# Reordering the attention steps after step 7: earlier transpose, context and split work, with the feed-forward square sums, squares and gelu moved within the step

A Trainium2 kernel in raw Bass, reviewed for correctness before it was run.

## The reference

~~~python
import numpy as np
import jax
import jax.numpy as jnp
def _softmax(x, axis=-1):
    return jax.nn.softmax(x, axis=axis)
def _gelu(x):
    return jax.nn.gelu(x, approximate=True)
def _silu(x):
    return jax.nn.silu(x)
def _sigmoid(x):
    return jax.nn.sigmoid(x)
def _layernorm(x, axis=-1, eps=1e-05):
    m = jnp.mean(x, axis=axis, keepdims=True)
    v = jnp.var(x, axis=axis, keepdims=True)
    return (x - m) / jnp.sqrt(v + eps)
def _scatter_add(tgt, idx, src, axis=0):
    return tgt.at[idx].add(src)
def _segment_sum(src, seg, n):
    return jax.ops.segment_sum(src, seg, n)
kernel_name = 'mk_seq_postln_d1_jaxref_r8_fb465f'
def setup_inputs(seed: int=0):
    np.random.seed(seed)
    _w = jnp.asarray
    def _L0_attn_setup():
        import jax, jax.numpy as jnp
        import numpy as np
        HEADS = 16
        DIM_HEAD = 64
        HEIGHT = 16
        KERNEL = 5
        DILATION = 1
        ALPHA = 32 ** 2
        def stable_softmax(t, axis=-1, alpha=ALPHA):
            t = t / alpha
            t = t - jax.lax.stop_gradient(jnp.max(t, axis=axis, keepdims=True))
            return jax.nn.softmax(t * alpha, axis=axis)
        key = jax.random.key(seed)
        ks = jax.random.split(key, 5)
        b, n, dim = (4, 4097, 128)
        inner = HEADS * DIM_HEAD
        x = jax.random.normal(ks[0], (b, n, dim), dtype=jnp.float32)
        w_qkv = jax.random.normal(ks[1], (dim, 3 * inner), dtype=jnp.float32) * dim ** (-0.5)
        w_out = jax.random.normal(ks[2], (inner, dim), dtype=jnp.float32) * inner ** (-0.5)
        b_out = jax.random.normal(ks[3], (dim,), dtype=jnp.float32) * 0.02
        w_th = jax.random.normal(ks[4], (HEADS, HEADS), dtype=jnp.float32) * HEADS ** (-0.5)
        return {'x': x, 'w_qkv': w_qkv, 'w_out': w_out, 'b_out': b_out, 'w_th': w_th}
    _L0_attn_in = _L0_attn_setup()
    def _L0_ffn_setup():
        import jax, jax.numpy as jnp
        import numpy as np
        EPS = 1e-08
        def _ternary_linear(x, w):
            alpha = jnp.mean(jnp.abs(w))
            w_t = jnp.sign(w) * (jnp.abs(w) > 0.5 * alpha).astype(w.dtype)
            w_q = w + jax.lax.stop_gradient(w_t - w)
            d = x.shape[-1]
            rms = jnp.sqrt(jnp.sum(x * x, axis=-1, keepdims=True)) / jnp.sqrt(jnp.asarray(d, x.dtype))
            x_norm = x / (rms + EPS)
            return jnp.einsum('bsd,fd->bsf', x_norm, w_q)
        key = jax.random.key(seed)
        k1, k2, k3 = jax.random.split(key, 3)
        d_model, d_ff = (128, 512)
        B, S = (4, 512)
        x = jax.random.normal(k1, (B, S, d_model), dtype=jnp.float32)
        w_up = jax.random.normal(k2, (d_ff, d_model), dtype=jnp.float32) * 0.02
        w_down = jax.random.normal(k3, (d_model, d_ff), dtype=jnp.float32) * 0.02
        return {'x': x, 'w_up': w_up, 'w_down': w_down}
    _L0_ffn_in = _L0_ffn_setup()
    _d = {'L0_attn_x': _L0_attn_in['x'], 'L0_attn_w_qkv': _L0_attn_in['w_qkv'], 'L0_attn_w_out': _L0_attn_in['w_out'], 'L0_attn_b_out': _L0_attn_in['b_out'], 'L0_attn_w_th': _L0_attn_in['w_th'], 'L0_ffn_w_up': _L0_ffn_in['w_up'], 'L0_ffn_w_down': _L0_ffn_in['w_down']}
    _x0 = _d['L0_attn_x']
    _d['L0_attn_x'] = jax.random.normal(jax.random.fold_in(jax.random.key(seed), 1), (2, 1024, 128), dtype=_x0.dtype)
    del _x0
    return _d
def reference(L0_attn_x, L0_attn_w_qkv, L0_attn_w_out, L0_attn_b_out, L0_attn_w_th, L0_ffn_w_up, L0_ffn_w_down):
    def _L0_attn_ref(x, w_qkv, w_out, b_out, w_th):
        import jax, jax.numpy as jnp
        import numpy as np
        HEADS = 16
        DIM_HEAD = 64
        HEIGHT = 16
        KERNEL = 5
        DILATION = 1
        ALPHA = 32 ** 2
        def stable_softmax(t, axis=-1, alpha=ALPHA):
            t = t / alpha
            t = t - jax.lax.stop_gradient(jnp.max(t, axis=axis, keepdims=True))
            return jax.nn.softmax(t * alpha, axis=axis)
        b, n, dim = x.shape
        h, d = (HEADS, DIM_HEAD)
        height, K, dil = (HEIGHT, KERNEL, DILATION)
        pad = dil * (K - 1) // 2
        scale = d ** (-0.5)
        kernel_numel = K * height
        seq_pad = -(n - 1) % height
        xp = jnp.pad(x, ((0, 0), (0, seq_pad), (0, 0))) if seq_pad > 0 else x
        qkv = xp @ w_qkv
        q, k, v = jnp.split(qkv, 3, axis=-1)
        if n == 1:
            return v @ w_out + b_out
        out_bos = v[:, :1]
        def to_heads(t):
            return t.reshape(b, -1, h, d).transpose(0, 2, 1, 3)
        q, k, v = map(to_heads, (q, k, v))
        q = q * scale
        k_bos, k = (k[:, :, 0], k[:, :, 1:])
        v_bos, v = (v[:, :, 0], v[:, :, 1:])
        q = q[:, :, 1:]
        X = q.shape[2] // height
        k = k.reshape(b, h, X, height, d)
        v = v.reshape(b, h, X, height, d)
        kp = jnp.pad(k, ((0, 0), (0, 0), (pad, pad), (0, 0), (0, 0)))
        vp = jnp.pad(v, ((0, 0), (0, 0), (pad, pad), (0, 0), (0, 0)))
        idx = jnp.arange(X)[:, None] + jnp.arange(K)[None, :] * dil
        kw = kp[:, :, idx].reshape(b, h, X, kernel_numel, d)
        vw = vp[:, :, idx].reshape(b, h, X, kernel_numel, d)
        kb = jnp.broadcast_to(k_bos[:, :, None, None, :], (b, h, X, 1, d))
        vb = jnp.broadcast_to(v_bos[:, :, None, None, :], (b, h, X, 1, d))
        kw = jnp.concatenate([kb, kw], axis=3)
        vw = jnp.concatenate([vb, vw], axis=3)
        qw = q.reshape(b, h, X, height, d)
        sim = jnp.einsum('bhnid,bhnjd->bhnij', qw, kw)
        seq_len = X * height
        q_range = jnp.arange(seq_len).reshape(X, height)
        k_range = jnp.pad(jnp.arange(seq_len).reshape(X, height), ((pad, pad), (0, 0)), constant_values=seq_len)
        kr = k_range[idx].reshape(X, kernel_numel)
        mask = q_range[:, :, None] < kr[:, None, :]
        mask = jnp.pad(mask, ((0, 0), (0, 0), (1, 0)), constant_values=False)
        mask_value = -jnp.finfo(sim.dtype).max
        sim = jnp.where(mask[None, None], mask_value, sim)
        attn = stable_softmax(sim, axis=-1)
        attn = jnp.einsum('gh,bhnij->bgnij', w_th, attn)
        out = jnp.einsum('bhnij,bhnjd->bhnid', attn, vw)
        out = out.transpose(0, 2, 3, 1, 4).reshape(b, X * height, h * d)
        out = jnp.concatenate([out_bos, out], axis=1)
        return (out @ w_out + b_out)[:, :n]
    def _L0_ffn_ref(x, w_up, w_down):
        import jax, jax.numpy as jnp
        import numpy as np
        EPS = 1e-08
        def _ternary_linear(x, w):
            alpha = jnp.mean(jnp.abs(w))
            w_t = jnp.sign(w) * (jnp.abs(w) > 0.5 * alpha).astype(w.dtype)
            w_q = w + jax.lax.stop_gradient(w_t - w)
            d = x.shape[-1]
            rms = jnp.sqrt(jnp.sum(x * x, axis=-1, keepdims=True)) / jnp.sqrt(jnp.asarray(d, x.dtype))
            x_norm = x / (rms + EPS)
            return jnp.einsum('bsd,fd->bsf', x_norm, w_q)
        h = jax.nn.gelu(_ternary_linear(x, w_up), approximate=False)
        return _ternary_linear(h, w_down)
    x = L0_attn_x
    x = _layernorm(x + _L0_attn_ref(x, L0_attn_w_qkv, L0_attn_w_out, L0_attn_b_out, L0_attn_w_th), axis=-1)
    x = _layernorm(x + _L0_ffn_ref(x, L0_ffn_w_up, L0_ffn_w_down), axis=-1)
    return x
_drawn_inputs = setup_inputs
def setup_inputs(seed=0):
    import zlib
    import numpy as np
    out = dict(_drawn_inputs(seed))
    spreads = {}
    factors = {'L0_attn_b_out': 2.782}
    for name, (base, spread) in spreads.items():
        noise = np.random.default_rng([zlib.crc32(name.encode()), seed]).standard_normal(out[name].shape)
        drawn = base * np.exp(spread * noise) if base else spread * noise
        out[name] = jnp.asarray(drawn.astype(out[name].dtype))
    for name, factor in factors.items():
        out[name] = (out[name] * factor).astype(out[name].dtype)
    return out
~~~

## The kernel before

This version passed the check below.

Parts that the change does not touch are left out, as marked.

~~~python
import concourse.bass as bass
from concourse import mybir
from contextlib import ExitStack
F32 = mybir.dt.float32
F32R = mybir.dt.float32r
BF16 = mybir.dt.bfloat16
ALU = mybir.AluOpType
ACT = mybir.ActivationFunctionType
AX = mybir.AxisListType
RADD = bass.bass_isa.ReduceOp.add
B, N, D = 2, 1024, 128
H, DH = 16, 64
INNER = H * DH
FF = 512
P = 128
BLK = 16
SEG = BLK + 1
WIN = 3 * SEG - 1
PITCH = 64
IL = 8
ITER_TOK = 512
ITERS = B * N // ITER_TOK
IBLK = ITER_TOK // BLK
CHUNK = 256
CBLK = CHUNK // BLK
CPAIR = CBLK // 2
STEP_BLK = 4
SLOTS = IBLK // STEP_BLK
TILES = 2 * STEP_BLK
NEG = -float(2.0 ** 100)
LEAD = 2 * BLK
SCALE = float(DH) ** -0.5
EPS_LN, EPS_RMS = 1e-5, 1e-8
TPI = ITER_TOK // P
CT = CHUNK // P
CHUNKS = B * N // CHUNK
STEPS = CHUNKS * 4
LAG = 2
O_LAG = 7
NT = B * N // P
FT = FF // P
def attention_ffn(nc, x, w_qkv, w_out, b_out, w_th, w_up, w_down, out, pt_rows):
    ctx = ExitStack()
    with ctx:
        def sb(name, shape, dt=F32):
            return ctx.enter_context(nc.sbuf_tensor(name, shape, dt))
        def sem(name):
            return ctx.enter_context(nc.semaphore(name))
        ident = sb("ident", [P, P])
        sel = sb("sel", [P, P], BF16)
        mask = sb("mask", [P, TILES * WIN], BF16)
        sel8 = sb("sel8", [P, IL])
        wth8 = sb("wth8", [P, H])
        kron = sb("kron", [P, P])
        zrow = sb("zrow", [LEAD, P])
# ... lines 56 to 95 left out
        with ExitStack() as prep:
            def pb(name, shape, dt=F32):
                return prep.enter_context(nc.sbuf_tensor(name, shape, dt))
            wT = pb("wT", [P, 24, P])
            w_sb = [pb(f"w_sb{i}", [P, INNER]) for i in range(2)]
            PT = pb("PT", [P, H, P])
# ... lines 102 to 104 left out
            R = pb("R", [P, H, P])
# ... lines 106 to 108 left out
        with ExitStack() as last:
            high5 = last.enter_context(nc.sbuf_tensor("gTh5", [P, FT, CHUNK], F32R))
            low5 = last.enter_context(nc.sbuf_tensor("gTl5", [P, FT, CHUNK], F32R))
            gT.append(last.enter_context(nc.sbuf_tensor("gT6", [P, FT, CHUNK], F32)))
            gTh.append(last.enter_context(nc.sbuf_tensor("gTh6", [P, FT, CHUNK], F32R)))
            gTl.append(last.enter_context(nc.sbuf_tensor("gTl6", [P, FT, CHUNK], F32R)))
            gT.append(last.enter_context(nc.sbuf_tensor("gT5", [P, FT, CHUNK], F32)))
            gTh.append(high5)
            gTl.append(low5)
            gsq = last.enter_context(nc.sbuf_tensor("gsq", [P, FT, CHUNK], F32))
            for n in range(6, 8):
                x1n.append(last.enter_context(nc.sbuf_tensor(f"x1n{n}", [P, CT, P], F32)))
                y2.append(last.enter_context(nc.sbuf_tensor(f"y2_{n}", [P, CT, P], F32)))
        with ExitStack() as attention:
            def ab(name, shape, dt=F32):
                return attention.enter_context(nc.sbuf_tensor(name, shape, dt))
# ... lines 125 to 128 left out
            AT = ab("AT", [P, 2, 512], F32R)
            Yb = [ab(f"Yb{i}", [P, CHUNK // IL, P]) for i in range(2)]
            E = [ab(f"E{i}", [P, TILES, PITCH]) for i in range(2)]
# ... lines 132 to 134 left out
        bank = [ctx.enter_context(nc.psum_tensor(f"bank{i}", [P, 512], F32)) for i in range(8)]
        S_BANK, F_BANK, Y_BANK, T_BANK, C_BANK, O_BANK = 0, [1, 3], [2, 3], 4, [5, 6], 7
# ... lines 137 to 146 left out
        MASKS = 1 + 4 + 2
# ... lines 148 to 151 left out
        s_T, s_ATh, s_ATl = map(sem, ("s_T", "s_ATh", "s_ATl"))
        s_C, s_CTh, s_CTl = map(sem, ("s_C", "s_CTh", "s_CTl"))
        s_O = sem("s_O")
        s_xr = [sem("s_xr"), sem("s_xr_last")]
# ... lines 156 to 165 left out
        FILLS = [("w", 0, 2, "A"), ("w", 2, 4, "D"), ("x", 0, 0, "AD"), ("w", 1, 3, "A"), ("w", 3, 5, "D"),
                 ("g", 0, 6, "AD"), ("g", 1, 7, "AD"), ("g", 2, 1, "AD"), ("g", 3, 4, "AD")]
        BETWEEN = [[("x", 1, 6, "AD"), ("w", 4, 5, "A")],
# ... lines 169 to 171 left out
        IN_STEP = [[("v0", 0, 7, "D")],
# ... lines 173 to 178 left out
        ALLF = FILLS + sum(BETWEEN, []) + sum(IN_STEP, [])
# ... lines 180 to 183 left out
        def bank_free(eng, kind, i):
            n = fill_no(kind, i) - 1
            for before in reversed(ALLF[:n]):
                if before[2] == ALLF[n][2]:
# ... lines 188 to 191 left out
                    return
        def need(eng, semaphore, count):
            if count > 0:
                eng.wait_ge(semaphore, count)
        def pieces(I, par):
            n = 0
            for q in range(2):
                for a in range(3):
                    s0 = 1 + (I % 2) * ITER_TOK + par * CHUNK + BLK * (q + a - 2)
                    n += 2 if s0 < 1 or s0 + CHUNK > N else 1
            n += (I % 2 and par) + 2 * (I % 2 == 0 and par == 0)
            return n
        def landed(c):
            return 16 * sum(pieces(*divmod(d, 2)) for d in range(c + 1))
        def row_parts(n):
            return 4 if n % 4 == 3 else 1
        def rows_done(n):
            return 16 * sum(row_parts(m) for m in range(n + 1))
        def own(n):
            return n - 4 if n >= CHUNKS - 2 else n % 2
        def stored(n):
            return 16 * sum(row_parts(m) for m in range(n + 1) if own(m) == own(n))
        def o_parts(s):
            if s < 28:
                return [divmod(s - O_LAG, 4)] if s >= O_LAG else []
            return {28: [(5, 1), (5, 2)], 29: [(5, 3)], 30: [(6, 0)], 31: []}[s]
        FIRST = [11 + 4 * n for n in range(5)] + [30]
        def ffn(s):
            return [(n, s - first) for n, first in enumerate(FIRST) if -1 <= s - first < (9, 9, 9, 9, 5, 1)[n]]
        UP_BANK = {5: (0, 2), 6: (0, 2), 7: (6, 5)}
        AT_BANK = {7: 5}
        XT_BANK = {5: 4, 7: 5}
        DN_BANK = {5: 4, 6: 3, 7: 0}
        def up_bank(n, t):
            return bank[UP_BANK.get(n, F_BANK)[t]]
        def at_bank(n):
            return bank[AT_BANK.get(n, F_BANK[1])]
        def xt_bank(n):
            return bank[XT_BANK.get(n, F_BANK[1])]
        def dn_bank(n):
            return bank[DN_BANK.get(n, F_BANK[0])]
        def ss_bank(n):
            return bank[O_BANK] if n >= 5 else dn_bank(n)
        def c_bank(s, q):
            return bank[(0, 2)[q] if s == 30 else C_BANK[q]]
        def y_bank(s, b):
            return Y_BANK[b if s == 0 else 0]
        def squared(n):
            return gT[0] if n < 4 else gT[2] if n % 2 else gsq
        def gset(n):
            return {5: 2, 6: 1}.get(n, 0)
        def heads(i):
            return [8 * (i // 2) + i % 2 + 2 * k for k in range(4)]
        def pair(b):
            return heads(b // 2)[2 * (b % 2):2 * (b % 2) + 2]
        def Y_first(b):
            a, c = pair(b)
            return Yb[0][:, :, :].rearrange("p t (h i) -> p h t i", i=IL)[:, a:c + 1:2]
        def Y_out(b, chunk_par, h0):
            return Yb[chunk_par][:, :, IL * h0:IL * h0 + 2 * IL].rearrange("p t (h i) -> p h t i", i=IL)
# ... lines 252 to 260 left out
        def _(sp):
# ... lines 262 to 277 left out
            def window(I, par):
                b = I // 2
                for q in range(2):
                    for a in range(3):
# ... lines 282 to 286 left out
                        elif s0 + CHUNK > N:
# ... lines 288 to 292 left out
                            first, last = 0, CPAIR - 1
                        else:
                            first, last = 0, CPAIR
                        src = x[b, s0 + 2 * BLK * first:s0 + 2 * BLK * last, :].rearrange("(m s) c -> s m c", s=2 * BLK)
                        sp.dma_start(raw[own, first:last, :], src[0:BLK]).then_inc(s_raw, 16)
                    if I % 2 == 0 and par == 0:
                        row = 64 * q + BLK
                        sp.dma_start(raw[row:row + SEG + 1:SEG, :, :],
                                     x[b, 0, :].unsqueeze(0).unsqueeze(1).broadcast_to([2, CPAIR, P])).then_inc(s_raw, 16)
            for i in range(2):
                sp.dma_start(w_ff[:, i, :].rearrange("p (t d) -> p t d", t=FT) if i == 0 else w_ff[:, 1, :],
                             w_up.rearrange("(t p) d -> p t d", p=P) if i == 0 else w_down).then_inc(s_wff, 16)
            sp.wait_ge(s_zero, 1)
            sp.wait_ge(s_raw0, 1)
# ... lines 307 to 318 left out
            def residual_rows(n):
                if n < CHUNKS - 1:
                    need(sp, f_res, n)
                else:
                    sp.wait_ge(s_xwl, CHUNKS)
                b, t0 = n // 4, 1 + n % 4 * CHUNK
                if n % 4 < 3:
                    sp.dma_start(xr[n == 7][:, :, :], x[b, t0:t0 + CHUNK, :].rearrange("(m p) c -> p m c", p=P)).then_inc(s_xr[n == 7], 16)
                else:
                    sp.dma_start(xr[n == 7][:, 0, :], x[b, t0:t0 + P, :]).then_inc(s_xr[n == 7], 16)
                    sp.dma_start(xr[n == 7][0:112, 1, :], x[b, t0 + P:t0 + P + 112, :]).then_inc(s_xr[n == 7], 16)
                    sp.dma_start(xr[n == 7][112:P - 1, 1, :], x[b, t0 + P + 112:N, :]).then_inc(s_xr[n == 7], 16)
                    sp.dma_start(xr[n == 7][P - 1:P, 1, :], x[b, 0:1, :]).then_inc(s_xr[n == 7], 16)
            def store(n):
# ... lines 333 to 335 left out
                if n % 4 < 3:
                    sp.dma_start(flat[t0:t0 + CHUNK, :].rearrange("(m p) c -> p m c", p=P), y2[own(n)][:, :, :]).then_inc(f_store[own(n)], 16)
                else:
                    sp.dma_start(flat[t0:t0 + P, :], y2[own(n)][:, 0, :]).then_inc(f_store[own(n)], 16)
                    sp.dma_start(flat[t0 + P:t0 + P + 112, :], y2[own(n)][0:112, 1, :]).then_inc(f_store[own(n)], 16)
# ... lines 341 to 453 left out
        def _(act):
# ... lines 455 to 462 left out
            def fills(fs):
                for kind, i, bk, who in fs:
# ... lines 465 to 478 left out
                    elif kind == "m":
                        o = Mh[:, :, 32 * i:32 * i + 32].rearrange("p h (a b) -> p a h b", b=IL)
                        copy(o, bank[bk][:, :].rearrange("p (a h b) -> p a h b", a=4, b=IL)).then_inc(s_eva, 1)
                    elif kind == "t" and i == 0:
                        copy(wuT[:, :], bank[bk][:, :]).then_inc(s_eva, 1)
                    elif kind == "t":
                        copy(wdT[:, :, :], bank[bk][:, :].rearrange("p (t c) -> p t c", t=4)).then_inc(s_eva, 1)
            fills(FILLS)
            for b in range(8):
# ... lines 488 to 491 left out
                if b == 3:
                    act.wait_ge(s_evd, read_no("D", "x", 0))
                    copy(xT17[:, 0, 2:IBLK + 2, 0:BLK], bank[0][:, :].rearrange("p (u s) -> p u s", s=BLK))
                    copy(xT17[:, 1, 0:2, 0:BLK], bank[0][:, 512 - LEAD:512].rearrange("p (u s) -> p u s", s=BLK)).then_inc(s_keys, 1)
            def ct_hi(s):
                if s % 4 == 0:
                    need(act, s_O, s // 4 - 1)
                for q in range(2):
                    act.wait_ge(s_C, 2 * s + 1 + q)
                    copy(ct_view(CTh[s // 4 % 2], s % 4, q), c_view(s, q)).then_inc(s_CTh, 1)
            def at_hi(s):
                act.wait_ge(s_T, s + 1)
                copy(AT[:, 0, :], bank[T_BANK][:, :]).then_inc(s_ATh, 1)
            def y_out(s, b):
                if s < STEPS - 4:
                    if s % 4 == 0 and b == 0:
                        need(act, s_S, s)
                    part = 8 + 2 * s + b
                    act.wait_ge(s_Y, part + 1)
                    copy(Y_out(b, part // 8 % 2, 2 * (part % 8)),
                         bank[y_bank(s, b)][:, :].rearrange("p (h t i) -> p h t i", h=2, i=IL)).then_inc(s_Ye, 1)
            def stage(n):
                need(act, f_aT, n)
                add_bias = lambda o, i: nc.scalar.activation(o, i, ACT.Identity, bias=b_sb[:, 0:1])
                if n % 4 < 3:
                    act.wait_ge(s_O, n + 1)
                    add_bias(attnS[:, :], bank[O_BANK][:, 0:CHUNK]).then_inc(f_stage, 1)
                else:
                    add_bias(attnS[:, CHUNK - 1:CHUNK], bosT[:, n // 4:n // 4 + 1])
                    act.wait_ge(s_O, n + 1)
                    add_bias(attnS[:, 0:CHUNK - 1], bank[O_BANK][:, 0:CHUNK - 1]).then_inc(f_stage, 1)
            def x1_hi(n):
                act.wait_ge(f_xT, n + 1)
                need(act, f_up, 2 * n)
                copy(x1Th[:, :], xt_bank(n)[:, 0:CHUNK]).then_inc(f_xTh, 1)
            def gelu(n, t):
                act.wait_ge(f_up, 2 * n + t + 1)
                if n < 5:
                    need(act, f_ss, n)
                elif n == 7:
                    act.wait_ge(f_gl, 10)
                nc.scalar.activation(gT[gset(n)][:, 2 * t:2 * t + 2, :], up_bank(n, t)[:, :].rearrange("p (f c) -> p f c", f=2),
                                     ACT.Gelu).then_inc(f_gelu, 1)
            def hidden_high(n, t):
                act.wait_ge(f_gelu, 2 * n + t + 1)
                need(act, f_dn, {5: 0, 6: 0, 7: 5}.get(n, n))
                o = slice(2 * t, 2 * t + 2)
                copy(gTh[gset(n)][:, o, :], gT[gset(n)][:, o, :]).then_inc(f_gh, 1)
            def squares(n, t):
                act.wait_ge(f_gelu, 2 * n + t + 1)
                o = slice(2 * t, 2 * t + 2)
# ... lines 543 to 548 left out
                nc.scalar.activation(squared(n)[:, o, :], gT[gset(n)][:, o, :], ACT.Square).then_inc(f_sum, 1)
            def down_out(n):
                act.wait_ge(f_dn, n + 1)
                need(act, f_back, n)
                copy(dS[:, :], dn_bank(n)[:, 0:CHUNK]).then_inc(f_dS, 1)
            def result(n):
                act.wait_ge(f_shift2, n + 1)
                for i in range(CT):
                    nc.scalar.activation(y2[own(n)][:, i, :], y2[own(n)][:, i, :], ACT.Identity, scale=rstd2[n % 2][:, i:i + 1],
                                         bias=shift2[n % 2][:, i:i + 1]).then_inc(f_out, 1)
            for s in range(STEPS):
                if s == LAG + 1:
                    act.wait_ge(s_pt, 32)
                if s == FIRST[0] - 1:
                    act.wait_ge(s_small, 32)
                if s > LAG:
                    ct_hi(s - LAG - 1)
                if 0 < s < O_LAG:
                    y_out(s, 0)
                if s >= LAG:
                    at_hi(s - LAG)
                if s == 0 or s >= O_LAG:
                    y_out(s, 0)
                if s < O_LAG:
                    y_out(s, 1)
                e = E[s % 2][:, :, 0:WIN]
                act.wait_ge(s_sub, s + 1)
                nc.scalar.activation(e, e, ACT.Exp).then_inc(s_exp, 1)
                if s >= O_LAG:
                    y_out(s, 1)
                if s < len(IN_STEP):
                    fills(IN_STEP[s])
                for n, k in ffn(s):
                    if k == -1:
                        stage(n)
                for n, k in ffn(s):
                    if k == 4 and n < 4:
                        down_out(n)
                        squares(n, 0)
                        squares(n, 1)
                    if k == 1:
                        x1_hi(n)
                    if k == 3 and n < 4:
                        hidden_high(n, 0)
                        hidden_high(n, 1)
                    if k == 2 and n < 4:
                        gelu(n, 0)
                        gelu(n, 1)
                    if k == 8 and n < 3:
                        result(n)
            at_hi(30)
            ct_hi(29)
            gelu(4, 0)
            at_hi(31)
            ct_hi(30)
            gelu(4, 1)
            ct_hi(31)
            x1_hi(5)
            stage(6)
            hidden_high(4, 0)
            hidden_high(4, 1)
            squares(4, 0)
            squares(4, 1)
            gelu(5, 0)
            gelu(5, 1)
            hidden_high(5, 0)
            hidden_high(5, 1)
            result(3)
            x1_hi(6)
            squares(5, 0)
            stage(7)
            gelu(6, 0)
            gelu(6, 1)
            hidden_high(6, 0)
            hidden_high(6, 1)
            down_out(4)
            squares(5, 1)
            down_out(5)
            squares(6, 0)
            squares(6, 1)
            x1_hi(7)
            down_out(6)
            gelu(7, 0)
            hidden_high(7, 0)
            gelu(7, 1)
            hidden_high(7, 1)
            squares(7, 0)
            squares(7, 1)
            down_out(7)
            result(4)
# ... lines 639 to 647 left out
        def _(dve):
# ... lines 649 to 713 left out
            def ternary(k):
                dve.wait_ge(s_ternd, k + 1)
                v.scalar_tensor_tensor(out=w_ff[:, k, :], in0=w_ff[:, k, :], scalar=tsum[:, 4 + k:5 + k],
                                       in1=tern[:, k, :], op0=ALU.is_gt, op1=ALU.subtract).then_inc(s_tern, 1)
            def ct_lo(s):
                for q in range(2):
                    dve.wait_ge(s_CTh, 2 * s + 1 + q)
                    v.tensor_tensor(ct_view(CTl[s // 4 % 2], s % 4, q), c_view(s, q),
                                    ct_view(f32(CTh[s // 4 % 2][:, :, :]), s % 4, q), ALU.subtract).then_inc(s_CTl, 1)
            def at_lo(s):
                dve.wait_ge(s_ATh, s + 1)
                v.tensor_tensor(AT[:, 1, :], bank[T_BANK][:, :], f32(AT[:, 0, :]),
                                ALU.subtract).then_inc(s_ATl, 1)
            def shift(s):
                k = s % 2
                scores = bank[S_BANK][:, 0:TILES * WIN].rearrange("p (t w) -> p t w", w=WIN)
                dve.wait_ge(s_S, s + 1)
                v.tensor_reduce(mx[k][:, :], scores, AX.X, ALU.max).then_inc(s_max, 1)
                dve.wait_ge(s_max, s + 1)
                v.tensor_tensor(E[k][:, :, 0:WIN], scores, mx[k][:, :].unsqueeze(2).broadcast_to([P, TILES, WIN]),
                                ALU.subtract).then_inc(s_sub, 1)
            def total(s):
# ... lines 736 to 740 left out
            def residual(n):
                dve.wait_ge(f_aT, n + 1)
                dve.wait_ge(s_xr[n == 7], rows_done(n) if n < 7 else 16 * row_parts(n))
                need(dve, f_x1n, CT * n)
                v.tensor_tensor(res[:, :, :], at_bank(n)[:, 0:CHUNK].rearrange("p (t c) -> p t c", t=CT),
                                xr[n == 7][:, :, :], ALU.add).then_inc(f_res, 1)
# ... lines 747 to 752 left out
                dve.wait_ge(f_var, CT * (n + 1))
                need(dve, f_roots, n - 1)
                v.tensor_tensor(var_in[n % 2][:, :, :], mv[n % 2][:, :, 1].unsqueeze(1).broadcast_to([P, 2, CT]), eps_ln[:, :, :],
                                ALU.add).then_inc(f_vin, 1)
# ... lines 757 to 762 left out
            def up_input(n):
                dve.wait_ge(f_scales, n + 1)
                if n < CHUNKS - 2:
                    need(dve, f_y2, CT * (n - 1))
                for i in range(CT):
                    v.tensor_scalar(x1n[own(n)][:, i, :], res[:, i, :], mv[n % 2][:, i, 0:1], scales[n % 2][:, 1, i:i + 1],
# ... lines 769 to 773 left out
            def hidden_high(n, t):
                dve.wait_ge(f_gelu, 2 * n + t + 1)
                need(dve, f_dn, n)
                o = slice(2 * t, 2 * t + 2)
                v.tensor_copy(gTh[gset(n)][:, o, :], gT[gset(n)][:, o, :]).then_inc(f_gh, 1)
            def hidden_low(n, t):
                dve.wait_ge(f_gh, 2 * n + t + 1)
                need(dve, f_dn, {5: 0, 6: 0, 7: 5}.get(n, n))
                o = slice(2 * t, 2 * t + 2)
                v.tensor_tensor(gTl[gset(n)][:, o, :], gT[gset(n)][:, o, :], f32(gTh[gset(n)][:, o, :]), ALU.subtract).then_inc(f_gl, 1)
            def hidden_sum(n):
                dve.wait_ge(f_ss, n + 1)
                need(dve, f_hroot, n)
                v.tensor_scalar(hss[:, :], ss_bank(n)[:, CHUNK:CHUNK + CT], 1.0 / FF, None, ALU.mult).then_inc(f_hss, 1)
            def second_sum(n):
# ... lines 789 to 794 left out
                dve.wait_ge(f_weight, n + 1)
                need(dve, f_store[own(n)], stored(n) - 16 * row_parts(n))
                for i in range(CT):
                    v.scalar_tensor_tensor(out=y2[own(n)][:, i:i + 1, :], in0=x1n[own(n)][:, i:i + 1, :],
# ... lines 799 to 803 left out
            def second_norm(n):
# ... lines 805 to 810 left out
                dve.wait_ge(f_agg2, CT * (n + 1))
                need(dve, f_rstd2, n)
                dve.wait_ge(f_floor, n + 1)
                v.tensor_tensor(var2[:, :], mv2[n % 2][:, :, 1], floor[:, :], ALU.add).then_inc(f_var2, 1)
            def result_shift(n):
                dve.wait_ge(f_rstd2, n + 1)
                need(dve, f_out, CT * (n - 1))
                v.scalar_tensor_tensor(out=shift2[n % 2][:, :], in0=mv2[n % 2][:, :, 0], scalar=-1.0, in1=rstd2[n % 2][:, :],
                                       op0=ALU.mult, op1=ALU.mult).then_inc(f_shift2, 1)
            def result(n):
                dve.wait_ge(f_rstd2, n + 1)
                for i in range(CT):
                    v.tensor_scalar(y2[own(n)][:, i, :], y2[own(n)][:, i, :], mv2[n % 2][:, i, 0:1], rstd2[n % 2][:, i:i + 1],
                                    ALU.subtract, ALU.mult).then_inc(f_out7, 1)
            dve.wait_ge(s_eps, 1)
            for s in range(STEPS):
                for n, k in ffn(s):
                    if k == 2:
                        x1_lo(n)
                if s == LAG + 1:
                    dve.wait_ge(s_pt, 32)
                if s > LAG:
                    ct_lo(s - LAG - 1)
                if s >= LAG:
                    at_lo(s - LAG)
                for n, k in ffn(s):
                    if k == 5 and n == 3:
                        hidden_sum(n)
                for n, k in ffn(s):
                    if k == 1:
                        input_scale(n)
                        up_input(n)
                shift(s)
                for n, k in ffn(s):
                    if k == 5 and n < 3:
                        hidden_sum(n)
                    if k == 5 and n == 3:
                        second_sum(n)
                    if k == 6 and n == 3:
                        second_norm(n)
                    if k == 0 and n == 5:
                        residual(n)
                if s == STEPS - 1:
                    input_scale(5)
                    up_input(5)
                if s < 2:
                    absolute_sum(s)
                if s == 2:
                    below(0)
                if s == 3:
                    ternary(0)
                if 4 <= s < O_LAG:
                    fills(IN_STEP[s - 1][-1:])
                total(s)
                for n, k in ffn(s):
                    if k == 5 and n < 3:
                        second_sum(n)
                    if k == 7:
                        result_shift(n)
                if s < 2:
                    fills(IN_STEP[s])
                if s == 2:
                    below(1)
                    mix_weights()
                if s == 3:
                    ternary(1)
                if s == 4:
                    fills(IN_STEP[4][:1])
                if s == 6:
                    fills(IN_STEP[6][-1:])
                for n, k in ffn(s):
                    if k == 0 and n < 5:
                        residual(n)
                    if k == 6 and n < 3:
                        second_norm(n)
            at_lo(30)
            ct_lo(29)
            at_lo(31)
            ct_lo(30)
            ct_lo(31)
            x1_lo(5)
            residual(6)
            hidden_low(4, 0)
            hidden_low(4, 1)
            input_scale(6)
            up_input(6)
            hidden_low(5, 0)
            hidden_low(5, 1)
            x1_lo(6)
            residual(7)
            hidden_low(6, 0)
            hidden_low(6, 1)
            input_scale(7)
            hidden_sum(4)
            up_input(7)
            second_sum(4)
            x1_lo(7)
            hidden_sum(5)
            second_norm(4)
            second_sum(5)
            hidden_sum(6)
            hidden_low(7, 0)
            second_norm(5)
            hidden_low(7, 1)
            result_shift(4)
            second_sum(6)
            hidden_sum(7)
            second_norm(6)
            result_shift(5)
# ... lines 920 to 924 left out
        def _(pe):
# ... lines 926 to 935 left out
            def fills(fs):
                for kind, i, bk, who in fs:
                    bank_free(pe, kind, i)
                    bnk = bank[bk]
                    if kind in "gp" and i % 2 == 0:
                        even = bnk
                        continue
                    if kind == "x":
                        pe.wait_ge(s_xq[i], 64 if i % 2 else 16)
                        for k in range(4):
                            ins = nc.tensor.transpose(bnk[:, P * k:P * k + P], xq[:, 4 * i + k, :], ident[:, :])
                    elif kind == "w":
                        if i < 4:
                            pe.wait_ge(s_wqk[i], 16)
                        else:
                            pe.wait_ge(s_wv, 16)
                        for k in range(4):
# ... lines 953 to 1015 left out
            pe.wait_ge(s_evd, read_no("D", "x", 1))
            pe.wait_ge(s_keys, 1)
            pe.wait_ge(s_zero, 2)
            pe.wait_ge(s_mask, MASKS)
            pe.wait_ge(s_sel, 1)
            def transposes(s):
                pe.wait_ge(s_norm, s + 1)
                need(pe, s_ATl, s)
                for r in range(2):
                    for f in range(2):
                        o = bank[T_BANK][:, 256 * r:256 * r + 256].rearrange("p (h s) -> p h s", s=BLK)
                        k = 4 * r + 2 * f
                        ins = nc.tensor.transpose(o[:, :, IL * f:IL * f + IL],
                                                  E[s % 2][:, k:k + 2, :].rearrange("p t w -> p (t w)"), ident[:, :])
                ins.then_inc(s_T, 1)
            def scores(s):
                need(pe, s_sub, s)
                if s % 4 == 0:
                    pe.wait_ge(s_Ye, 2 * s + 8)
                j, I = s % SLOTS, s // SLOTS
                for tile in range(TILES):
                    r, f, q = tile // 4, tile // 2 % 2, tile % 2
                    blk = STEP_BLK * j + 2 * r + q
                    ytile = 2 * (blk % CBLK) + f
                    keys = xT17[:, I, :, :].rearrange("p u s -> p (u s)")[:, SEG * blk:SEG * blk + WIN]
                    for lo in range(0, P, 32):
                        mm(bank[S_BANK][lo:lo + 32, WIN * tile:WIN * tile + WIN], Yb[s // 4 % 2][:, ytile, lo:lo + 32], keys,
                           start=(tile == 0), stop=False, skip_group_check=True)
                if s % (2 * SLOTS) == 0:
                    ins = mm(bank[S_BANK][:, 0:TILES * WIN], sel[:, :], mask[:, :], start=False, stop=True, skip_group_check=True)
                else:
                    late = slice(2 * SEG - 1, WIN)
                    ins = mm(bank[S_BANK][:, 0:TILES * WIN].rearrange("p (t w) -> p t w", w=WIN)[:, :, late], sel[:, :],
                             mask[:, :].rearrange("p (t w) -> p t w", w=WIN)[:, :, late],
                             start=False, stop=True, skip_group_check=True)
                ins.then_inc(s_S, 1)
            def c_part(s):
                pe.wait_ge(s_ATl, s + 1)
                need(pe, s_CTl, 60 if s == 31 else 2 * s if s < 30 else 0)
                if s == 30:
                    pe.wait_ge(s_sub, STEPS)
                    pe.wait_ge(s_Ye, 64)
                if s % 4 == 0:
                    pe.wait_ge(s_xwl, s // 4 + 1)
                for r in range(2):
                    m, col = 2 * (s % 4) + r, slice(256 * r, 256 * r + 256)
                    for n, (a, c) in enumerate(((0, 0), (1, 0), (0, 1))):
                        ins = []
                        for q in range(2):
                            row = slice(64 * q, 64 * q + WIN)
                            ins.append(mm(c_bank(s, q)[:, col], xw[s // 4 % 2][row, m, c, :], AT[row, a, col],
                                          start=(n == 0), stop=(n == 2)))
                for i in ins:
                    i.then_inc(s_C, 1)
            def o_part(n, p):
                if p == 0:
                    pe.wait_ge(s_CTl, 8 * (n + 1))
                    need(pe, f_stage, n)
                for h in range(4 * p, 4 * p + 4):
                    ins = split3(bank[O_BANK][:, 0:CHUNK], Mh[:, h, :], Ml[:, h, :], CTh[n % 2][:, h, :], CTl[n % 2][:, h, :],
# ... lines 1076 to 1078 left out
            def attn_back(n):
                pe.wait_ge(f_stage, n + 1)
                if n < 5:
                    need(pe, f_gelu, 2 * n)
                elif n == 6:
                    pe.wait_ge(f_gelu, 10)
# ... lines 1085 to 1092 left out
            def up(n, t):
                if n < 5 and t == 0:
                    need(pe, f_y2, CT * n)
                if n == 4 and t == 1:
                    pe.wait_ge(f_res, 6)
                if n == 6:
# ... lines 1099 to 1113 left out
            def down_back(n):
# ... lines 1115 to 1117 left out
                ins.then_inc(f_back, 1)
            def square_sum(n):
                pe.wait_ge(f_sum, 2 * n + 2)
                need(pe, f_hss, n)
                for i in range(CT):
                    for t in range(FT):
                        for lo in range(0, P, 32):
                            ins = mm(ss_bank(n)[lo:lo + 32, CHUNK + i:CHUNK + i + 1],
                                     squared(n)[:, t, P * i + lo:P * i + lo + 32], ones[:, 0:1],
                                     start=(t == 0), stop=(t == FT - 1), skip_group_check=True)
                ins.then_inc(f_ss, 1)
            def keep_busy(bk, count):
                for i in range(count):
                    mm(bank[bk][:, 0:CHUNK], wuT[:, 0:P], wuT[:, 0:CHUNK], start=True, stop=True)
            def queries(s, b):
                if s < STEPS - 4:
                    pe.wait_ge(s_Ye, 8 + 2 * s + b - (s == 0))
                    c = (s // 4 + 1) % 6
                    y_part(y_bank(s, b), slice(c * CHUNK, c * CHUNK + CHUNK), (4 * (s % 4) + 2 * b, 4 * (s % 4) + 2 * b + 1))
            for s in range(STEPS):
                if 0 < s < O_LAG:
                    queries(s, 0)
                if s == LAG:
                    pe.wait_ge(s_eva, read_no("A", "p", 2))
                    pe.wait_ge(s_evd, read_no("D", "p", 3))
                if s >= LAG:
                    transposes(s - LAG)
                scores(s)
                if s == FIRST[0]:
                    pe.wait_ge(s_evd, read_no("D", "x", 3))
                    pe.wait_ge(s_eva, read_no("A", "t", 1))
                for n, k in ffn(s):
                    if k == 5:
                        down_back(n)
                    if k == 0:
                        attn_back(n)
                    if k == 2 and n < 4 or k == 4 and n == 4:
                        up(n, 0)
                        up(n, 1)
                if s == 0 or s >= O_LAG:
                    queries(s, 0)
                for n, k in ffn(s):
                    if k == 5:
                        square_sum(n)
                if s == O_LAG:
                    pe.wait_ge(s_eva, read_no("A", "m", 3))
                    pe.wait_ge(s_evd, read_no("D", "m", 3))
                for part in o_parts(s):
                    o_part(*part)
                for n, k in ffn(s):
                    if k == 4 and n < 4:
                        down(n)
                    if k == 1:
                        x1_T(n)
                queries(s, 1)
                if s < len(IN_STEP):
                    fills(IN_STEP[s])
                if s >= LAG:
                    c_part(s - LAG)
            transposes(30)
            o_part(6, 1)
            c_part(30)
            transposes(31)
            o_part(6, 2)
            c_part(31)
            x1_T(5)
            o_part(6, 3)
            attn_back(6)
            o_part(7, 0)
            up(5, 0)
            up(5, 1)
            o_part(7, 1)
            o_part(7, 2)
            x1_T(6)
            o_part(7, 3)
            up(6, 0)
            up(6, 1)
            attn_back(7)
            down(4)
            down(5)
            down_back(4)
            square_sum(4)
            down(6)
            down_back(5)
            x1_T(7)
            square_sum(5)
            down_back(6)
            up(7, 0)
            up(7, 1)
            square_sum(6)
            keep_busy(2, 5)
            down(7)
            square_sum(7)
            down_back(7)
_INS = ["L0_attn_x", "L0_attn_w_qkv", "L0_attn_w_out", "L0_attn_b_out", "L0_attn_w_th", "L0_ffn_w_up", "L0_ffn_w_down"]
def kernel(**inputs):
# ... lines 1214 to 1218 left out
    for name in _INS:
        a = np.ascontiguousarray(inputs[name])
        arrays[f"in_{name}"] = a
        args.append(nc.dram_tensor(f"in_{name}", a.shape, mybir.dt.from_np(a.dtype), kind="ExternalInput").ap())
    out = nc.dram_tensor("out", (B, N, D), F32, kind="ExternalOutput").ap()
    pt_rows = nc.dram_tensor("pt_rows", (H, P, P), F32, kind="Internal").ap()
# ... lines 1225 to 1228 left out
~~~

## The change

From step 7 (`TURN`) on, the attention pipeline is shortened by one step. PE runs `c_part(s - 2)` before `scores(s)` and `transposes(s - 1)` after it, and ACT and DVE reorder their high and low splits to match. The square-sum matmuls go inside `scores`, so `hidden_sum` can run before `shift`. ACT does `squares` before the exponential and `gelu` right after it. The drain is shortened, and the last context product, `c_part(31)`, takes the spare banks 0 and 2.

~~~diff
--- before.py
+++ after.py
@@ -36,8 +36,9 @@
 CHUNKS = B * N // CHUNK
 STEPS = CHUNKS * 4
 LAG = 2
 O_LAG = 7
+TURN = 7
 NT = B * N // P
 FT = FF // P
 def attention_ffn(nc, x, w_qkv, w_out, b_out, w_th, w_up, w_down, out, pt_rows):
     ctx = ExitStack()
@@ -232,9 +233,9 @@
             return bank[DN_BANK.get(n, F_BANK[0])]
         def ss_bank(n):
             return bank[O_BANK] if n >= 5 else dn_bank(n)
         def c_bank(s, q):
-            return bank[(0, 2)[q] if s == 30 else C_BANK[q]]
+            return bank[(0, 2)[q] if s == 31 else C_BANK[q]]
         def y_bank(s, b):
             return Y_BANK[b if s == 0 else 0]
         def squared(n):
             return gT[0] if n < 4 else gT[2] if n % 2 else gsq
@@ -560,22 +561,35 @@
                 if s == LAG + 1:
                     act.wait_ge(s_pt, 32)
                 if s == FIRST[0] - 1:
                     act.wait_ge(s_small, 32)
-                if s > LAG:
+                if LAG < s <= TURN:
                     ct_hi(s - LAG - 1)
-                if 0 < s < O_LAG:
+                if 0 < s < TURN:
                     y_out(s, 0)
-                if s >= LAG:
+                if LAG <= s <= TURN:
                     at_hi(s - LAG)
-                if s == 0 or s >= O_LAG:
+                if s == 0 or s == TURN:
                     y_out(s, 0)
-                if s < O_LAG:
+                if s >= TURN:
+                    ct_hi(s - 2)
+                    at_hi(s - 1)
+                if s > TURN:
+                    y_out(s, 0)
+                if s < TURN:
                     y_out(s, 1)
+                for n, k in ffn(s):
+                    if k == 4 and n < 4:
+                        squares(n, 0)
+                        squares(n, 1)
                 e = E[s % 2][:, :, 0:WIN]
                 act.wait_ge(s_sub, s + 1)
                 nc.scalar.activation(e, e, ACT.Exp).then_inc(s_exp, 1)
-                if s >= O_LAG:
+                for n, k in ffn(s):
+                    if k == 2 and n < 4:
+                        gelu(n, 0)
+                        gelu(n, 1)
+                if s >= TURN:
                     y_out(s, 1)
                 if s < len(IN_STEP):
                     fills(IN_STEP[s])
                 for n, k in ffn(s):
@@ -583,27 +597,20 @@
                         stage(n)
                 for n, k in ffn(s):
                     if k == 4 and n < 4:
                         down_out(n)
-                        squares(n, 0)
-                        squares(n, 1)
                     if k == 1:
                         x1_hi(n)
                     if k == 3 and n < 4:
                         hidden_high(n, 0)
                         hidden_high(n, 1)
-                    if k == 2 and n < 4:
-                        gelu(n, 0)
-                        gelu(n, 1)
                     if k == 8 and n < 3:
                         result(n)
-            at_hi(30)
-            ct_hi(29)
+            ct_hi(30)
+            at_hi(31)
             gelu(4, 0)
-            at_hi(31)
-            ct_hi(30)
+            ct_hi(31)
             gelu(4, 1)
-            ct_hi(31)
             x1_hi(5)
             stage(6)
             hidden_high(4, 0)
             hidden_high(4, 1)
@@ -828,23 +835,27 @@
                     if k == 2:
                         x1_lo(n)
                 if s == LAG + 1:
                     dve.wait_ge(s_pt, 32)
-                if s > LAG:
+                if LAG < s <= TURN:
                     ct_lo(s - LAG - 1)
-                if s >= LAG:
+                if LAG <= s <= TURN:
                     at_lo(s - LAG)
-                for n, k in ffn(s):
-                    if k == 5 and n == 3:
+                if s > TURN:
+                    ct_lo(s - 2)
+                for n, k in ffn(s):
+                    if k == 5:
                         hidden_sum(n)
+                shift(s)
+                if s == TURN:
+                    ct_lo(s - 2)
+                if s >= TURN:
+                    at_lo(s - 1)
                 for n, k in ffn(s):
                     if k == 1:
                         input_scale(n)
                         up_input(n)
-                shift(s)
-                for n, k in ffn(s):
-                    if k == 5 and n < 3:
-                        hidden_sum(n)
+                for n, k in ffn(s):
                     if k == 5 and n == 3:
                         second_sum(n)
                     if k == 6 and n == 3:
                         second_norm(n)
@@ -882,12 +893,10 @@
                     if k == 0 and n < 5:
                         residual(n)
                     if k == 6 and n < 3:
                         second_norm(n)
-            at_lo(30)
-            ct_lo(29)
+            ct_lo(30)
             at_lo(31)
-            ct_lo(30)
             ct_lo(31)
             x1_lo(5)
             residual(6)
             hidden_low(4, 0)
@@ -1027,9 +1036,9 @@
                         k = 4 * r + 2 * f
                         ins = nc.tensor.transpose(o[:, :, IL * f:IL * f + IL],
                                                   E[s % 2][:, k:k + 2, :].rearrange("p t w -> p (t w)"), ident[:, :])
                 ins.then_inc(s_T, 1)
-            def scores(s):
+            def scores(s, sums=()):
                 need(pe, s_sub, s)
                 if s % 4 == 0:
                     pe.wait_ge(s_Ye, 2 * s + 8)
                 j, I = s % SLOTS, s // SLOTS
@@ -1040,8 +1049,10 @@
                     keys = xT17[:, I, :, :].rearrange("p u s -> p (u s)")[:, SEG * blk:SEG * blk + WIN]
                     for lo in range(0, P, 32):
                         mm(bank[S_BANK][lo:lo + 32, WIN * tile:WIN * tile + WIN], Yb[s // 4 % 2][:, ytile, lo:lo + 32], keys,
                            start=(tile == 0), stop=False, skip_group_check=True)
+                for n in sums:
+                    square_sum(n)
                 if s % (2 * SLOTS) == 0:
                     ins = mm(bank[S_BANK][:, 0:TILES * WIN], sel[:, :], mask[:, :], start=False, stop=True, skip_group_check=True)
                 else:
                     late = slice(2 * SEG - 1, WIN)
@@ -1050,10 +1061,10 @@
                              start=False, stop=True, skip_group_check=True)
                 ins.then_inc(s_S, 1)
             def c_part(s):
                 pe.wait_ge(s_ATl, s + 1)
-                need(pe, s_CTl, 60 if s == 31 else 2 * s if s < 30 else 0)
-                if s == 30:
+                need(pe, s_CTl, 2 * s if s < 31 else 0)
+                if s == 31:
                     pe.wait_ge(s_sub, STEPS)
                     pe.wait_ge(s_Ye, 64)
                 if s % 4 == 0:
                     pe.wait_ge(s_xwl, s // 4 + 1)
@@ -1134,16 +1145,20 @@
                     pe.wait_ge(s_Ye, 8 + 2 * s + b - (s == 0))
                     c = (s // 4 + 1) % 6
                     y_part(y_bank(s, b), slice(c * CHUNK, c * CHUNK + CHUNK), (4 * (s % 4) + 2 * b, 4 * (s % 4) + 2 * b + 1))
             for s in range(STEPS):
-                if 0 < s < O_LAG:
+                if 0 < s < TURN:
                     queries(s, 0)
                 if s == LAG:
                     pe.wait_ge(s_eva, read_no("A", "p", 2))
                     pe.wait_ge(s_evd, read_no("D", "p", 3))
-                if s >= LAG:
+                if LAG <= s <= TURN:
                     transposes(s - LAG)
-                scores(s)
+                if s > TURN:
+                    c_part(s - 2)
+                scores(s, [n for n, k in ffn(s) if k == 5])
+                if s > TURN:
+                    transposes(s - 1)
                 if s == FIRST[0]:
                     pe.wait_ge(s_evd, read_no("D", "x", 3))
                     pe.wait_ge(s_eva, read_no("A", "t", 1))
                 for n, k in ffn(s):
@@ -1153,32 +1168,31 @@
                         attn_back(n)
                     if k == 2 and n < 4 or k == 4 and n == 4:
                         up(n, 0)
                         up(n, 1)
-                if s == 0 or s >= O_LAG:
+                if s == 0 or s >= TURN:
                     queries(s, 0)
-                for n, k in ffn(s):
-                    if k == 5:
-                        square_sum(n)
-                if s == O_LAG:
+                if s == TURN:
+                    c_part(s - 2)
+                    transposes(s - 1)
                     pe.wait_ge(s_eva, read_no("A", "m", 3))
                     pe.wait_ge(s_evd, read_no("D", "m", 3))
                 for part in o_parts(s):
                     o_part(*part)
                 for n, k in ffn(s):
                     if k == 4 and n < 4:
                         down(n)
+                queries(s, 1)
+                for n, k in ffn(s):
                     if k == 1:
                         x1_T(n)
-                queries(s, 1)
                 if s < len(IN_STEP):
                     fills(IN_STEP[s])
-                if s >= LAG:
+                if LAG <= s < TURN:
                     c_part(s - LAG)
-            transposes(30)
-            o_part(6, 1)
             c_part(30)
             transposes(31)
+            o_part(6, 1)
             o_part(6, 2)
             c_part(31)
             x1_T(5)
             o_part(6, 3)
~~~

## The check

The check is the build for the chip, then a run in the instruction-level simulator with its race detector on. The run must end, and the outputs must be finite and agree with the reference within bounds. The ways it can end:

A. it passes
B. a data race: two accesses to the same memory (SBUF, PSUM or DRAM) that nothing orders, a PSUM bank conflict among them
C. a semaphore race: a wait that different increments can meet, or an increment or clear that is not ordered with a wait and can change what the wait sees
D. deadlock or hang: instructions wait on each other for ever, whether the build finds the cycle, the simulator stops, or the run times out
E. NaN or inf turns up in an output or on the way
F. wrong values: finite, but they differ from the reference by more than the check allows
G. a read of memory that was never written or still holds another tile's data, or an access out of bounds
H. the build refuses the kernel: no space, an operand or instruction that the hardware rules do not allow, or a check of the builder such as low-precision accumulation
I. the chip stops the program with an error

## The review, before the run

**Coverage.** `transposes` runs 0–5 in steps 2–7, 6 also in step 7, 7–30 in steps 8–31, then 31. `c_part` runs 0–4 in steps 2–6, 5 in step 7, 6–29 in steps 8–31, then 30 and 31. `ct_hi`/`ct_lo` and `at_hi`/`at_lo` give the same unbroken sequences, so the counts on `s_T`, `s_C`, `s_ATl` and `s_CTl` stay exact.

**AT (single buffer).** `at_hi(x+1)` must follow `c_part(x)`. ACT always runs `ct_hi(x)`, which waits for `s_C`, before `at_hi(x+1)`. This holds at step 7 and in the tail. Safe.

**Bank 4 and E.** `transposes(s)` needs `s_ATl >= s`. `shift(s+1)` rewrites the E buffer that `transposes(s-1)` read, and it waits for `scores(s+1)`, which PE issues later. Safe.

**CTh.** `ct_hi(4m)` now runs at step 4m+2 and needs `s_O >= m-1`. For m=2..6 that comes from `o_part(m-2, 3)` in the same PE step. Ahead of it PE has `c_part`, `scores`, `transposes` and `queries(s, 0)`, which need only results of step s-1 or earlier from ACT, DVE and Pool. The FFN phases there are k = -1, 3, 7, with no PE work. No cycle.

**Tail banks.** `c_part(30)` on banks 5/6 needs `s_CTl >= 60`. `c_part(31)` on banks 0/2 waits for `s_sub >= 32` and `s_Ye >= 64` (8 + 2·28 = 64). `up(5, ·)` reuses banks 0/2 after `o_part(7, 0)`, which waits for `s_CTl >= 64`. Safe.

**Written bits.** `square_sum` opens groups in bank 1 while the score group is open in bank 0. Different banks, so the bits do not interfere.

**Bank 1, the least trusted place.** For n < 5, `ss_bank(n)` is `dn_bank(n)`, bank 1. Columns 0–255 hold the down product and columns 256–257 the square sums.

Before the change, ACT ran `down_out(n)` and then both `squares`. The wait `f_sum >= 2n+2` therefore implied that the bank had been copied out. PE also ran `down_back(n)` ahead of `square_sum(n)`. Both orderings are now gone.

- ACT at k=4 runs `squares(n, 0)`, `squares(n, 1)`, the exponential, `y_out(s, 1)` and only then `down_out(n)`, which reads `dn_bank(n)[:, 0:CHUNK]`.
- PE at k=5 runs `square_sum(n)` inside `scores`, before `down_back(n)`.

Take n=0: `down_out(0)` is in ACT step 15 and `square_sum(0)` in PE step 16. PE's waits are `s_ATl >= 15`, `s_CTl >= 28`, `s_sub >= 16`, `s_Ye >= 40`, `f_sum >= 2` and nothing for `f_hss`. `s_Ye = 40` is `y_out(15, 1)`, just before `down_out(0)` on ACT. No visible wait covers `f_dS`, so PE's write and ACT's read of bank 1 are unordered. The same happens for n=1, 2, 3.

A second pair follows. `hidden_sum(n)` on DVE reads columns 256–257 after `f_ss`. PE goes on to `down_back(n)`, whose body is not shown but very likely transposes back into bank 1. Nothing shown makes PE wait for `f_hss` first.

The bytes are disjoint, so values should survive. The Trainium skill's PSUM page says two engines in one bank and quadrant collide even at disjoint columns. The old code respects this for n >= 5 by placing the sums in `O_BANK`. About 32 score matmuls separate the waits from the sums, so the accesses may not overlap in time, but that is not an ordering.

**Deadlock.** `squares` now precedes the exponential. It would hang if its unseen waits needed Pool work placed after that step's normalisation. `down(n)` at k=4 makes late Pool placement unlikely. If `squares` lacks a wait for `f_gl`, its in-place write of `gT[0]` could also race the low split. `gelu` needs `up` from earlier in the same PE step, and `x1_T` after `queries(s, 1)` is acyclic.

**Numerics and build.** The operations, shapes and dtypes are unchanged.

Chances: A 22%, B 66%, C 1%, D 6%, E 1%, F 2%, G 1%, H 0.5%, I 0.5%.

Forecast: B

## The result

The version failed with a data race.

~~~text
PsumBankConflict: PSUM bank conflict (core 0): PE WRITE(bank1) and the earlier Activation READ(bank1) both use PSUM bank 1, partitions 0-31, and nothing orders them: the earlier instruction is Activation instruction #136 and engine PE is only synchronized with Activation instructions through #135. Two engines may not access one 2048-byte PSUM bank within the same 32-partition quadrant at the same time, reads included and whether or not their bytes overlap (here partitions 0-127 on Activation and 0-31 on PE): the bank is one single-ported RAM per partition and the hardware does not arbitrate. On trn2 the NEFF runs to completion and NRT reports TRAINIUM_NC_ERROR_TYPE_PSUM_COLLISION (NRT_EXEC_COMPLETED_WITH_ERR, code 1004), a colliding read can return corrupted data and a colliding Activation or DVE write is mostly dropped; measured for every pairing of a PE write, an Activation read or write and a DVE read or write in one block, clean across quadrants and across banks. Order the two with a semaphore wait, or put them on different banks. (neuron-cc's scheduler fences such pairs, in a pass concourse does not run; Tile serializes the accesses to each PSUM bank.)
Prior Instruction I-697 : ACT Activation wait:S[f_dn]>=1 out=[dt.float32@dS_set:[[256, 128], [1, 256]]] in=[dt.float32@bank1_set:[[512, 128], [1, 256]], 0, 1, 0] func=ActivationFunctionType.Copy  update:S[f_dS]++1
Current Instruction I-3604 :  PE Matmult wait:S[f_sum]>=2 out=[dt.float32@bank1_set+256:[[512, 32], [1, 1]]] in=[dt.float32@ones_set:[[128, 128], [1, 1]], dt.float32@gT_set:[[1024, 128], [1, 32]]] start_tensor_calc=True stop_tensor_calc=False tile_size=(128, 32) tile_position=(0, 0) 
~~~

## The repair

A later version passed the same check. Against the failing version:

~~~diff
--- before.py
+++ after.py
@@ -836,24 +836,25 @@
                         x1_lo(n)
                 if s == LAG + 1:
                     dve.wait_ge(s_pt, 32)
                 if LAG < s <= TURN:
                     ct_lo(s - LAG - 1)
                 if LAG <= s <= TURN:
                     at_lo(s - LAG)
                 if s > TURN:
                     ct_lo(s - 2)
-                for n, k in ffn(s):
-                    if k == 5:
-                        hidden_sum(n)
                 shift(s)
                 if s == TURN:
                     ct_lo(s - 2)
+                for n, k in ffn(s):
+                    if k == 5:
+                        dve.wait_ge(f_back, n + 1)
+                        hidden_sum(n)
                 if s >= TURN:
                     at_lo(s - 1)
                 for n, k in ffn(s):
                     if k == 1:
                         input_scale(n)
                         up_input(n)
                 for n, k in ffn(s):
                     if k == 5 and n == 3:
                         second_sum(n)
@@ -1045,18 +1046,19 @@
                 for tile in range(TILES):
                     r, f, q = tile // 4, tile // 2 % 2, tile % 2
                     blk = STEP_BLK * j + 2 * r + q
                     ytile = 2 * (blk % CBLK) + f
                     keys = xT17[:, I, :, :].rearrange("p u s -> p (u s)")[:, SEG * blk:SEG * blk + WIN]
                     for lo in range(0, P, 32):
                         mm(bank[S_BANK][lo:lo + 32, WIN * tile:WIN * tile + WIN], Yb[s // 4 % 2][:, ytile, lo:lo + 32], keys,
                            start=(tile == 0), stop=False, skip_group_check=True)
                 for n in sums:
+                    pe.wait_ge(f_dS, n + 1)
                     square_sum(n)
                 if s % (2 * SLOTS) == 0:
                     ins = mm(bank[S_BANK][:, 0:TILES * WIN], sel[:, :], mask[:, :], start=False, stop=True, skip_group_check=True)
                 else:
                     late = slice(2 * SEG - 1, WIN)
                     ins = mm(bank[S_BANK][:, 0:TILES * WIN].rearrange("p (t w) -> p t w", w=WIN)[:, :, late], sel[:, :],
                              mask[:, :].rearrange("p (t w) -> p t w", w=WIN)[:, :, late],
                              start=False, stop=True, skip_group_check=True)
                 ins.then_inc(s_S, 1)
~~~

## Which parts matter

Each of these was run through the same check:

- only the part of the repair at lines 845 to 847 (from `for n, k in ffn(s):`) of the failing version: failed with a data race, as before
- only the part of the repair at lines 851 to 851 (from `if s >= TURN:`) of the failing version: failed with a data race, as before
- only the part of the repair at lines 1054 to 1054 (from `square_sum(n)`) of the failing version: failed with a data race ("PsumBankConflict: PSUM bank conflict (core 0): DVE READ(bank1) and the earlier PE WRITE(bank1) both use PSUM bank 1, partitions 0-31, and nothing orders them: the earlier instruction is PE instruction #1386 and engine DVE is only synchronized with PE instructions through #1379. Two engines may not access one 2048-byte PSUM bank within the same 32-partition quadrant at the same time, reads included and whether or not their bytes overlap (here partitions 0-127 on PE and 0-127 on DVE): the bank is one single-ported RAM per partition and the hardware does no")
- the repair without its part at lines 845 to 847 (from `for n, k in ffn(s):`) of the failing version: failed with a data race ("PsumBankConflict: PSUM bank conflict (core 0): DVE READ(bank1) and the earlier PE WRITE(bank1) both use PSUM bank 1, partitions 0-31, and nothing orders them: the earlier instruction is PE instruction #1386 and engine DVE is only synchronized with PE instructions through #1379. Two engines may not access one 2048-byte PSUM bank within the same 32-partition quadrant at the same time, reads included and whether or not their bytes overlap (here partitions 0-127 on PE and 0-127 on DVE): the bank is one single-ported RAM per partition and the hardware does no")
- the repair without its part at lines 851 to 851 (from `if s >= TURN:`) of the failing version: deadlocked ("DeadlockException: Deadlock detected! / simulate(): machine quiescent with 13 timeline(s) still parked — deadlock: /   core 0 I-132: parked on SemWait { wait: SyncWait { sync_type: semaphore, id: 135, ant_name: Some("s_xw_low"), wait_mode: sem_ge_imm, wait_value: Some(5), wait_reg: None }, receive_overhead_ns: 0 }")
- the repair without its part at lines 1054 to 1054 (from `square_sum(n)`) of the failing version: failed with a data race, as before

## Why

**The shared bank.** For n < 5, `ss_bank(n)` returns `dn_bank(n)`, which is bank 1. The down product occupies columns 0–255 and the square sums columns 256–257. ACT reads the first in `down_out(n)`. PE writes the second in `square_sum(n)`, and DVE reads it in `hidden_sum(n)`.

**What ordered them before.** On ACT, for n < 4, `down_out(n)` came before both `squares`. PE's `pe.wait_ge(f_sum, 2 * n + 2)` therefore also covered the read. On PE, `down_back(n)` came before `square_sum(n)`, so `f_ss` also meant that `down_back(n)` was done. Both were program orders: `square_sum` itself did not wait for `f_dS`, nor `hidden_sum` for `f_back`. The waits inside `down_back` are left out.

**What the change did.** ACT now runs `squares` before the exponential, with `down_out(n)` later in the step. PE runs `square_sum(n)` inside `scores`, ahead of `down_back(n)`.

**The first message, n = 0.** `FIRST[0]` is 11, so k = 4 is step 15 and k = 5 is step 16.

- In step 15 ACT issues both `squares`, the exponential, `y_out(15, 1)` and then `down_out(0)`. The last is the prior instruction shown: it waits for `f_dn` >= 1 and reads bank 1.
- In step 16 PE's `scores(16)` waits for `s_Ye` >= 2·16 + 8 = 40. That is the increment of `y_out(15, 1)`, part 39.
- PE's `f_sum` >= 2 is met even earlier. The write shown, at column 256 with `start_tensor_calc=True`, is the first matmul of `square_sum(0)`.

So PE knows ACT only up to the instruction before `down_out(0)`. This fits "only synchronized with Activation instructions through #135" against #136.

**The second conflict.** With only `pe.wait_ge(f_dS, n + 1)` added, the check fails on a DVE read of bank 1 against an earlier PE write. `hidden_sum(n)` waits for `f_ss`, but PE now issues more bank 1 work after that. After the last square-sum matmul come one mask matmul, four transposes and then `down_back(n)`. The gap from #1379 to #1386 is seven, which fits those five plus two instructions of `down_back`. Its body is left out, so this is an inference, and the message does not give n.

**The repair.**

- `pe.wait_ge(f_dS, n + 1)` makes PE wait until `down_out(n)` has read the bank. It is a real cure for the first pair. Without it, either of the other two parts alone still fails with a data race as before.
- `dve.wait_ge(f_back, n + 1)` makes `hidden_sum(n)` wait for `down_back(n)`. It cures the second pair.
- The parts at 845–847 and 851 are the two halves of moving `hidden_sum` behind `shift`. If the early call stays, the DVE race stays.
- If the later call is missing, `hidden_sum(0)` to `hidden_sum(3)` never run. `square_sum(1)`, inside `scores(20)`, needs `f_hss` >= 1, which `hidden_sum(0)` was to supply; other waits may park before it. The tool prints a different parked timeline, on `s_xw_low`. That deadlock comes from the cut, not from the fault.

**Not settled.** The wait on `f_back` without the move, and the move without that wait, were not run. By the code the move alone should not suffice: `shift` waits for `s_S`, which the mask matmul raises before `down_back`. Undoing only the ACT or only the PE reorder was also not run.

## On a chip

It could do harm on a chip. The Trainium skill's page "PSUM — Partial Sum Buffer" says two engines in one bank and quadrant collide even at disjoint columns, that the run ends with status 1004, and that colliding reads mostly return wrong data, here the down product in `dS` or the square sums. Whether the accesses would actually overlap in time is not shown; the tool says that nothing orders them.

## The review in hindsight

The review was right. The deciding step was to ask what had ordered bank 1 before the change: "The wait `f_sum >= 2n+2` therefore implied that the bank had been copied out." It then counted PE's waits at step 16 and found that `s_Ye = 40` stops at `y_out(15, 1)`, "just before `down_out(0)` on ACT". This is the gap the tool reports between #135 and #136.

It also named the second pair, `hidden_sum(n)` against `down_back(n)`, which appeared once the first pair was ordered. Its hedge that `down_back` "very likely" writes bank 1 was proper, since that body is left out.

Its doubts about `squares`, a possible hang and an in-place race on `gT[0]`, were left open. The repaired version passed with `squares` in the new place, so neither showed in this check.

## What to carry to other kernels

When a producer is moved earlier on its engine, list what its semaphore used to imply about the instructions that stood before it, and give each lost implication that another engine still relies on and that nothing else covers its own wait, or put the accesses on different banks. Do this on both sides of the semaphore, and again after the first repair: here one move on PE exposed a second conflict with DVE. Check PSUM by bank and quadrant, because disjoint columns do not make two engines safe.
